# A change to a kernel

A Trainium2 kernel in raw Bass. Each change is traced through the code before it is run; then its result is given, and at the end why.

## The inputs

The reference program's inputs, by name, type and shape:

~~~text
L0_attn_a_x: float32 [8, 1024, 256]
L0_attn_a_in_proj_w: float32 [1024, 256]
L0_attn_a_in_proj_b: float32 [1024]
L0_attn_a_conv_w: float32 [512, 1, 4]
L0_attn_a_conv_b: float32 [512]
L0_attn_a_x_proj_w: float32 [32, 512]
L0_attn_a_x_proj_b: float32 [32]
L0_attn_a_dt_proj_w: float32 [512, 512]
L0_attn_a_dt_proj_b: float32 [512]
L0_attn_a_A_log: float32 [512, 16]
L0_attn_a_D_param: float32 [512]
L0_attn_a_out_proj_w: float32 [256, 512]
L0_attn_a_out_proj_b: float32 [256]
L0_attn_a_norm_alpha: float32 [256]
L0_attn_a_norm_bias: float32 [256]
L0_attn_a_in_norm_alpha: float32 [256]
L0_attn_a_in_norm_bias: float32 [256]
L0_attn_b_Wq: float32 [256, 256]
L0_attn_b_bq: float32 [256]
L0_attn_b_Wk: float32 [256, 256]
L0_attn_b_bk: float32 [256]
L0_attn_b_Wv: float32 [256, 256]
L0_attn_b_bv: float32 [256]
L0_attn_b_Wo: float32 [256, 256]
L0_attn_b_bo: float32 [256]
L0_ffn_router_w: float32 [16, 256]
L0_ffn_router_b: float32 [16]
L0_ffn_expert_w: float32 [16, 256, 256]
~~~

## The kernel

This version passes the check below. Parts that the changes do not touch are left out, as marked.

~~~python
import math
from contextlib import ExitStack
import concourse.bass as bass
from concourse import mybir
NB, L, D = 8, 1024, 256
E, N, TAPS = 512, 16, 4
P = 128
NT = L // P
NTILES = NB * NT
KD, EB = D // P, E // P
CH = 16
NC = P // CH
SL = CH + 1
ST = EB * N
# ... lines 15 to 18 left out
RB = 32
X, TOPK = 16, 6
# ... lines 21 to 23 left out
AHEAD = 64
def build(nc, dram, out):
    f32, bf16 = mybir.dt.float32, mybir.dt.bfloat16
    ALU, ACT, AX = mybir.AluOpType, mybir.ActivationFunctionType, mybir.AxisListType
    ctx = ExitStack()
    with ctx:
        def sb(name, shape, dt=f32):
            return ctx.enter_context(nc.sbuf_tensor(name, shape, dt))
        def sig(name):
            return ctx.enter_context(nc.semaphore(name))
# ... lines 34 to 52 left out
        be_row = sb("be_row", [P, D])
# ... lines 54 to 62 left out
        zr = [sb(f"zr{k}", [P, ST, P]) for k in range(2)]
        hb = [sb(f"hb{k}", [P, ST, SL]) for k in range(2)]
# ... lines 65 to 67 left out
        xt = [sb(f"xt{k}", [P, D]) for k in range(2)]
        x1b = [sb(f"x1b{k}", [P, D]) for k in range(2)]
        xn = sb("xn", [P, D])
# ... lines 71 to 73 left out
        yg = sg
        sz = [sb(f"sz{k}", [P, EB, P]) for k in range(2)]
        xcv = [sb(f"xcv{k}", [P, EB, P]) for k in range(2)]
# ... lines 77 to 82 left out
        u = [sb(f"u{k}", [P, EB, P]) for k in range(2)]
        bcv = sb("bcv", [RB, P])
        st = sb("st", [P, 4, 6])
        mv = sb("mv", [P, 4, 2])
        r1a = [sb(f"r1a{k}", [P, 1]) for k in range(2)]
        r1b = [sb(f"r1b{k}", [P, 1]) for k in range(2)]
# ... lines 89 to 96 stand in the diff
        mxn = sb("mxn", [P, D])
        mxT = [sb(f"mxT{k}", [P, KD, P]) for k in range(2)]
        macc = [sb(f"macc{k}", [P, D]) for k in range(2)]
        mst = sb("mst", [P, 6])
        mmv = sb("mmv", [P, 2])
# ... lines 102 to 104 left out
        ex = sb("ex", [P, X + 2])
# ... lines 106 to 109 left out
        bias = prod[:].rearrange("p a b c -> p (a b c)")[:, 0:3 * P + D + EB]
        left = prod[:].rearrange("p a b c -> p (a b c)")[:, 1024:1024 + 3 * P + D]
        big = [t[:].rearrange("p a b -> p (a b)") for t in zr]
        AW = KD * L
# ... lines 114 to 116 left out
        r1, r2 = (half_major(1, n) for n in range(2))
# ... lines 118 to 121 left out
        ac = sb("ac", [P, 50])
        TG = 512
        NG = L // TG
# ... lines 125 to 127 left out
        def x_rows(n):
            return rows_of((hb, sz + u)[n // NT % 2], n % NT)
        def x3_rows(n):
            return rows_of((bbc, cbc)[n // NT % 2], n % NT)
        F0, F1, YP, G0, G1 = (ctx.enter_context(nc.psum_tensor(f"ps{k}", [P, 512], f32)) for k in range(5))
        trio = ctx.enter_context(nc.psum_tensor("ps_dA", [P, 3 * 512], f32))
# ... lines 134 to 140 stand in the diff
        GM, YT = (G0,), G1
        G4 = (G0, G1, F0, F1)
        XP = 512 - P
        QUAD = (BC, YP, F0, F1)
        s_w2, s_win, s_heavy = sig("s_w2"), sig("s_win"), sig("s_heavy")
# ... lines 146 to 156 stand in the diff
        act_x = ("ln", "rs", "nmr", "xn", "xTs", "ex")
        pe_x = ("xT", "lg", "mm")
        sp_x = ("o_even", "o_odd")
        dve_a = ("st", "mv", "xn", "qk1", "qk2", "hm", "cv", "qs", "ks", "s1", "s2", "hn", "cw", "cs", "cc", "mx", "nm",
                 "rs", "rl", "v", "kvm", "og", "x2", "x3")
        act_a = ("ln", "rn", "xTs", "pjs", "l1", "r1", "l2", "r2", "sa", "e", "kvs")
# ... lines 163 to 166 left out
        M = {n: sig("m_" + n) for n in dve_m + act_m + pool_m + pe_m + sp_m}
        R = {n: sig("x_" + n) for n in dve_x + act_x + pe_x + sp_x}
        R["o"] = (R["o_even"], R["o_odd"])
        A["x"] = (A["x_even"], A["x_odd"])
        def head_start(eng, *groups):
            for d, names in groups:
                for n in names:
                    eng.sem_inc(d[n], AHEAD)
# ... lines 175 to 179 left out
        def pipeline(eng, step, first=4):
            edge = {-2: "LF", -1: "LFG", 0: "LFGS", 1: "LFGSB", 2: "LFGSBX", NTILES - 3: "FGSBXY",
# ... lines 182 to 191 left out
        def products_done(eng, i, c):
            eng.wait_ge(M["prodp"], AHEAD + i * NC + c + 1)
# ... lines 194 to 201 left out
        def late_pair(s):
            q = LATE.index(s)
            return (NTILES - 2, X // 2 - HELD + q) if q < HELD else (NTILES - 1, q - HELD)
        def in_time(i, p):
            return not (isinstance(i, int) and i == NTILES + 1 and p >= X // 2 - HELD)
        F2 = (F0, YP)
        def early_tile(i, c, back=0):
            if not isinstance(i, int) or i < NTILES:
                return None
            n = (i - NTILES - 1) * NC + c + EARLY - back
            return n if 0 <= n < NT else None
        def norm_bank(n):
            return (F2 if n < NT else (F0, F1))[n % 2]
        def routed(b, t):
            n = (b - 1) * NT + t + 1
# ... lines 217 to 222 stand in the diff
            half, at, w = t0 // HT, t0 % HT, s1 - s0
            return (prod[:].rearrange("p n t e -> p e n t")[:, :, :, at:at + w],
                    hb[c % 2][:].rearrange("p (e n) s -> p e n s", e=EB)[:, :, :, s0:s1],
                    cbc[half][:, :, at:at + w].rearrange("p (e n) s -> p e n s", e=1).broadcast_to([P, EB, N, w]))
        block = ctx.enter_context(nc.Block())
        x2d, bcd = dram["x2d"], dram["bcd"]
        @block.sync
        def _(sp):
# ... lines 231 to 233 left out
            sp.wait_ge(M["xn"], AHEAD)
            sp.dma_start(xt[0][:], flat_tile(dram["x"], 0)).then_inc(M["x"], 16)
            sp.dma_start(bias, dram["biases"]).then_inc(s_bias, 16)
# ... lines 237 to 241 left out
            def passed():
                sp.sem_inc(s_passed, 1)
            def spread_rows(k, w, h):
                return bcd[k, h, w].partition_broadcast(P)
            def step(i, k, stages):
                if "S" in stages:
                    sp.wait_ge(M["bt"], AHEAD + i * NC)
                    sp.dma_start(bbc[1][:], spread_rows(k, 0, 1)).then_inc(M["bb1"], 16)
                if "B" in stages:
                    sp.wait_ge(M["x1"], AHEAD + i - 1)
                    sp.dma_start(xt[1][:], flat_tile(dram["x"], i - 1)).then_inc(M["xr"], 16)
# ... lines 253 to 255 left out
                if "L" in stages:
                    sp.wait_ge(M["xn"], AHEAD + i + 3)
                    sp.dma_start(xt[0][:], flat_tile(dram["x"], i + 3)).then_inc(M["x"], 16)
                if "G" in stages:
                    sp.wait_ge(M["bcv"], AHEAD + i + 2)
                    sp.dma_start(bcd[1 - k].rearrange("h w n t -> (w n) h t"),
                                 bcv[:].rearrange("r (h t) -> r h t", h=2)).then_inc(M["bcd"], 16)
                    sp.wait_ge(M["bcd"], AHEAD + (i + 2) * 16)
                    passed()
                    sp.wait_ge(M["bt"], AHEAD + i * NC + HC)
# ... lines 266 to 270 left out
                if "Y" in stages:
                    sp.wait_ge(R["ac"], AHEAD + (i - 2) * (X + 1))
# ... lines 273 to 290 left out
            for b in range(NB + 1):
# ... lines 292 to 294 left out
                for n in range(max(b - 1, 0) * NT, b * NT):
                    sp.wait_ge(R["ac"], AHEAD + (n + NTILES + 1) * (X + 1))
                    sp.dma_start(flat_tile(out, n), macc[n % 2][:]).then_inc(R["o"][n % 2], 16)
            for k in range(2):
                sp.wait_ge(R["o"][k], AHEAD + NTILES * 16)
        @block.gpsimd
        def _(g):
            head_start(g, (M, pool_m))
            TT = nc.gpsimd.tensor_tensor
# ... lines 304 to 306 left out
            def product(i, k, c):
                g.wait_ge(M["scan"], AHEAD + i * NC + c + 1)
                g.wait_ge(M["y"], AHEAD + i * 4 + c // QC - 1)
                if c == 0:
                    g.wait_ge(M["cc0"], AHEAD + (i + 1) * 16)
                    multiply(c, 1, CH).then_inc(M["prodp"], 1)
                elif c == HC:
                    multiply(c, 0, 1)
                    g.wait_ge(M["cc1"], AHEAD + (i + 1) * 16)
                    multiply(c, 1, CH).then_inc(M["prodp"], 1)
                elif c < NC - 1:
                    multiply(c, 0, CH).then_inc(M["prodp"], 1)
                else:
                    multiply(c, 0, CH)
            def last_product(i):
                g.wait_ge(M["hs"], AHEAD + i + 1)
                multiply(NC - 1, CH, SL).then_inc(M["prodp"], 1)
            def inputs(i, k, c):
# ... lines 325 to 327 left out
                g.wait_ge(M["sq"], AHEAD + i * NC + c - 1)
                g.wait_ge(M["st0"], AHEAD + i * NC + c - 1)
                t0, half = c * CH, c // HC
                TT(hb[c % 2][:].rearrange("p (e n) s -> p e n s", e=EB)[:, :, :, 1:SL],
                   u[k][:, :, t0:t0 + CH].rearrange("p e (n s) -> p e n s", n=1).broadcast_to([P, EB, N, CH]),
                   bbc[half][:, :, t0 - half * HT:t0 - half * HT + CH].rearrange("p (e n) s -> p e n s", e=1)
                   .broadcast_to([P, EB, N, CH]), ALU.mult).then_inc(M["bt"], 1)
            def extra(i, k, c, stages):
                if c == 1 and "G" in stages:
                    g.wait_ge(M["ldt"], AHEAD + i + 2)
                    g.wait_ge(M["xcv"], AHEAD + i + 2)
                    TT(u[1 - k][:], dt[:], xcv[1 - k][:], ALU.mult).then_inc(M["u"], 1)
                if c == 3 and "G" in stages:
                    g.wait_ge(M["ss"], AHEAD + i + 2)
                    g.wait_ge(M["yg"], AHEAD + (i if "B" in stages else 0))
                    TT(sz[1 - k][:], zt[:], sg[:], ALU.mult).then_inc(M["sz"], 1)
                if c == 5 and "F" in stages:
# ... lines 345 to 350 stand in the diff
                        product(i, k, c)
                    extra(i, k, c, stages)
                    if c == NC - 1 and "S" in stages:
                        last_product(i)
                    if c < NC - 2 and "S" in stages:
                        inputs(i, k, c + 2)
                    if c >= NC - 2 and "G" in stages:
                        inputs(i + 1, 1 - k, c + 2 - NC)
            g.wait_ge(s_w, 16 * len(resident))
            pipeline(g, step)
        @block.scalar
        def _(a):
# ... lines 363 to 368 stand in the diff
            a.wait_ge(s_setup, 2)
            def decays(i, k, lo, hi):
                if lo == 0:
                    a.wait_ge(M["ldt"], AHEAD + i + 1)
                    a.wait_ge(M["dA"], AHEAD + (i - 1) * NC)
                for s in range(lo, hi):
                    last = act(zr[k][:, s, :], dt[:, s // N, :], ACT.Relu, bias=10.0, scale=aneg[:, s:s + 1])
                if hi == ST:
                    last.then_inc(M["zr"], 1)
            def exponentials(i, k, c):
                if c == 0:
                    a.wait_ge(M["zr"], AHEAD + i + 1)
                a.wait_ge(M["scan"], AHEAD + i * NC + c)
                act(dA3[:, :, 1:SL], zr[k][:, :, c * CH:(c + 1) * CH], ACT.Exp, bias=-10.0).then_inc(M["dA"], 1)
            def squares(i, c):
# ... lines 384 to 398 stand in the diff
                act(yT[:], YT[:, half * D:(half + 1) * D], ACT.Copy).then_inc(M["yt"], 1)
            def route_norm(n):
                a.wait_ge(R["mv"], AHEAD + n + 1)
                act(ms[:, 0:1], mmv[:, 1:2], ACT.Ln, bias=1e-5).then_inc(R["ln"], 1)
                a.wait_ge(R["ln"], AHEAD + n + 1)
                act(ms[:, 1:2], ms[:, 0:1], ACT.Exp, scale=-0.5).then_inc(R["rs"], 1)
                a.wait_ge(R["nmm"], AHEAD + n + 1)
                a.wait_ge(R["rs"], AHEAD + n + 1)
                act(ms[:, 14:15], ms[:, 13:14], ACT.Identity, scale=ms[:, 1:2]).then_inc(R["nmr"], 1)
            def route_norm2(n, x):
                a.wait_ge(R["nmr"], AHEAD + n + 1)
                a.wait_ge(R["xT"], AHEAD + n)
                act(mxn[:], x, ACT.Identity, bias=ms[:, 14:15], scale=ms[:, 1:2]).then_inc(R["xn"], 1)
# ... lines 412 to 415 left out
            def route_init(n, k, x, stored):
                a.wait_ge(R["router"], AHEAD + n * ROUTER + 8)
                stored()
                a.wait_ge(R["ac"], AHEAD + n * (X + 1))
                act(macc[k][:], x, ACT.Identity, bias=ms[:, 12:13]).then_inc(R["ac"], 1)
            def route_exp(n):
                a.wait_ge(R["nm"], AHEAD + n + 1)
                act(ex[:, 0:X], lgt[:], ACT.Exp, bias=ms[:, 2:3], accum_out=ms[:, 3:4]).then_inc(R["ex"], 1)
# ... lines 424 to 431 left out
            def norm_scale(n):
                k = n % 2
                ln_exp()
                a.wait_ge(A["mv"], AHEAD + n + 1)
                act(sc[:, 2 * k:2 * k + 1], mv[:, k, 1:2], ACT.Ln, bias=1e-5).then_inc(A["ln"], 1)
                a.wait_ge(A["ln"], AHEAD + n + 1)
                act(sc[:, 2 * k + 1:2 * k + 2], sc[:, 2 * k:2 * k + 1], ACT.Exp, scale=-0.5).then_inc(A["rn"], 1)
# ... lines 439 to 443 left out
            def step(i, k, stages):
                L_, F, G_, S_, B, X_ = (n in stages for n in "LFGSBX")
                kept = None
                if k == 0:
                    kept = (NT // 2 - 1 if (i + 2) % NT == 0 else 0) if isinstance(i, int) else i // 2 % (NT // 2)
                for c in range(NC):
                    if early_tile(i, c) is not None:
                        norm_scale(early_tile(i, c))
                    if early_tile(i, c, 1) is not None:
                        norm_copy(early_tile(i, c, 1))
                    if c == 0 and F:
                        a.wait_ge(M["nx"], AHEAD + i + 3)
                        a.wait_ge(M["xnT"], AHEAD + i + 2)
# ... lines 457 to 475 stand in the diff
                        route_norm(i - 2)
                    if c == 0 and F:
                        a.wait_ge(M["xnT"], AHEAD + i + 3)
                        a.wait_ge(M["z"], AHEAD + i + 2)
                        for j in range(KD):
                            act(xnT[:, j, :], F0[:, j * P:(j + 1) * P], ACT.Identity, bias=be_in[:, j:j + 1],
                                scale=ga_in[:, j:j + 1]).then_inc(M["xnTs"], 1)
                    if c == 1:
                        if isinstance(i, int) and i == -2:
                            a.wait_ge(s_zero, 1)
                        if F:
                            a.wait_ge(M["conv"], AHEAD + i + 2)
                            history, ends = xin[:, :, 0:TAPS - 1], xin[:, :, P:]
                            if kept is None:
                                act(history, ends, ACT.Copy).then_inc(M["carry"], 1)
                            else:
                                act(history, ends, ACT.Identity, scale=carry[:, bass.ds(kept, 1)]).then_inc(M["carry"], 1)
                        if X_:
                            route_copy(i - 2, k, F1)
                    if c == 2 and G_:
                        a.wait_ge(M["zb"], AHEAD + i + 2)
                        a.wait_ge(M["xcv"], AHEAD + i + 2)
                        a.wait_ge(M["op"], AHEAD + (i if B else 0))
                        act(sg[:], zt[:], ACT.Exp, scale=-1.0).then_inc(M["ez"], 1)
                        a.wait_ge(M["ez"], AHEAD + i + 2)
                        act(sg[:], sg[:], ACT.Ln, bias=1.0).then_inc(M["lz"], 1)
                        a.wait_ge(M["lz"], AHEAD + i + 2)
                        act(sg[:], sg[:], ACT.Exp, scale=-1.0).then_inc(M["ss"], 1)
# ... lines 504 to 516 stand in the diff
                            act(dtt[:], dtt[:], ACT.Exp).then_inc(M["edt"], 1)
                            a.wait_ge(M["edt"], AHEAD + i + 3)
                            a.wait_ge(M["u"], AHEAD + (i + 2 if G_ else 0))
                            act(dt[:], dtt[:], ACT.Ln, bias=1.0).then_inc(M["ldt"], 1)
                        if X_ and in_time(i, X // 2 - 1):
                            route_init(i - 2, k, x1b[k][:], lambda: a.wait_ge(R["o"][k], AHEAD + (i - 2 - k) * 8))
                    if G_ and c < NC - 1:
# ... lines 524 to 526 left out
                    if c == 5 and S_:
                        copy_sums(i, 0)
                    if c == 4 and F:
                        a.wait_ge(M["xcc"], AHEAD + i + 3)
                        a.wait_ge(M["sz"], AHEAD + (i + 2 if G_ else 0))
                        act(sg[:], xc[:], ACT.Exp, scale=-1.0).then_inc(M["ex"], 1)
                        a.wait_ge(M["ex"], AHEAD + i + 3)
                        act(sg[:], sg[:], ACT.Ln, bias=1.0).then_inc(M["lx"], 1)
                        a.wait_ge(M["lx"], AHEAD + i + 3)
                        act(sg[:], sg[:], ACT.Exp, scale=-1.0).then_inc(M["sx"], 1)
            step(-3, 1, "L")
# ... lines 538 to 541 left out
            def log_of(b, m, dst, mmd, done, c0):
# ... lines 543 to 546 left out
                act(dst[:, j, g], QUAD[m][:], ACT.Ln, bias=ac[:, c0 + j:c0 + j + 1]).then_inc(A[done], 1)
            def reciprocal_of(b, m, dst, ready, done):
# ... lines 549 to 551 left out
                act(dst[:, j, g], dst[:, j, g], ACT.Exp, scale=-1.0).then_inc(A[done], 1)
            def attend(b, s):
                if s < 12:
                    w, (j, g) = s // 4, group(s % 4)
                    a.wait_ge(A["pj"], AHEAD + b * 12 + s + 1)
                    o, bias = (qa, ka, va)[w][:, j, g], b_qkv[:, w, j:j + 1]
                    if w < 2:
                        sigmoid(o, QUAD[s % 4][:], bias=bias, accum_out=ac[:, s:s + 1]).then_inc(A["pjs"], 1)
                    else:
                        act(o, QUAD[s % 4][:], ACT.Identity, bias=bias).then_inc(A["pjs"], 1)
# ... lines 562 to 616 left out
        def _(pe):
# ... lines 618 to 628 left out
            def sums_back(i, half):
                pe.wait_ge(M["yt"], AHEAD + i * 2 + half + 1)
# ... lines 631 to 634 left out
            def route(n, k, bank):
                pe.wait_ge(R["xn"], AHEAD + n + 1)
# ... lines 637 to 645 left out
            def experts_mm(n, k, lo, hi, banks, fresh=False):
                for p in range(lo, hi):
                    r = p - len(banks) + (0 if p >= len(banks) else X // 2)
                    if fresh and p < len(banks):
                        pe.wait_ge(R["ac"], AHEAD + n * (X + 1))
                    else:
                        pe.wait_ge(R["ac"], AHEAD + n * (X + 1) + 2 * r + 3 - (0 if p >= len(banks) else X + 1))
# ... lines 653 to 658 left out
            def skip(i, k):
                for e in range(EB):
                    last = mm(YP[:].rearrange("p (t e) -> p e t", e=EB)[:, e, :], ddp[:, e, :], xcv[k][:, e, :], start=(e == 0),
                              stop=False)
                last.then_inc(M["sk"], 1)
            def transposes(n):
                pe.wait_ge(A["xn"], AHEAD + n + 1)
                pe.wait_ge(A["xTs"], AHEAD + n - 1)
                for j in range(KD):
                    last = nc.tensor.transpose(norm_bank(n)[:, j * P:(j + 1) * P], xn[:, j * P:(j + 1) * P], ident[:])
                last.then_inc(A["xT"], 1)
            def step(i, k, stages):
                F, S_, B, X_, Y = (n in stages for n in "FSBXY")
                if isinstance(i, int) and i == 1:
                    pe.wait_ge(s_w2, 16 * len(rows))
                def pair(c):
                    if c < 7 and Y and in_time(i, c + 1):
                        experts_mm(i - 3, 1 - k, c + 1, c + 2, GM)
                    if c == 7 and X_ and not (isinstance(i, int) and i == NTILES + 1):
                        experts_mm(i - 2, k, 0, 1, GM)
                for c in range(NC):
# ... lines 680 to 686 stand in the diff
                    if c == 0 and F:
                        pe.wait_ge(M["xn"], AHEAD + i + 3)
                        pe.wait_ge(M["dtb"], AHEAD + i + 2)
                        pe.wait_ge(R["router"], AHEAD + (i - 2) * ROUTER)
                        for j in range(KD):
                            last = nc.tensor.transpose(F0[:, j * P:(j + 1) * P], xn[:, j * P:(j + 1) * P], ident[:])
                        last.then_inc(M["xnT"], 1)
                    if c == 1:
                        if B:
                            sums_back(i - 1, 1)
                        if isinstance(i, int) and i == -2:
                            pe.wait_ge(s_win, 16)
                        if F:
                            pe.wait_ge(M["xnTs"], AHEAD + (i + 3) * KD)
# ... lines 701 to 705 left out
                        if X_:
                            pe.wait_ge(M["bcv"], AHEAD + min_tiles(i + 2, stages))
                            route(i - 2, k, F1)
                    if c == 2:
                        if B:
                            pe.wait_ge(M["yg"], AHEAD + i)
# ... lines 712 to 717 left out
                    if c == 3 and S_:
                        sum_states(i, 0)
                    if c == 4 and F:
                        if isinstance(i, int) and i == -2:
                            pe.wait_ge(s_zero, 4)
                        pe.wait_ge(M["xib"], AHEAD + i + 3)
# ... lines 724 to 731 left out
                    if c == 4 and F:
                        if X_:
                            pe.wait_ge(R["lgb"], AHEAD + i - 1)
                        pe.wait_ge(M["bcv"], AHEAD + i + 2)
                        add_bias(F1, b_z)
                        for m in range(EB):
                            for j in range(KD):
                                last = mm(F1[:, m * P:(m + 1) * P], w_in[:, j, (EB + m) * P:(EB + m + 1) * P],
# ... lines 740 to 746 stand in the diff
                        sum_states(i, 1)
                    if c == 6 and F:
                        if isinstance(i, int) and i == -2:
                            pe.wait_ge(s_heavy, 16 * len(heavy))
                        pe.wait_ge(M["xcv"], AHEAD + i + 3)
                        pe.wait_ge(M["zb"], AHEAD + i + 3)
                        for e in range(EB):
                            last = mm(F1[0:RB, XP:XP + P], w_xp[:, e, :], xcv[k][:, e, :], start=(e == 0),
                                      stop=(e == EB - 1))
                        last.then_inc(M["bc"], 1)
                        pe.wait_ge(M["xcc"], AHEAD + i + 3)
                        add_bias(F0, b_dt)
                        for m in range(EB):
                            for e in range(EB):
                                last = mm(F0[:, m * P:(m + 1) * P], w_dt[:, e, m * P:(m + 1) * P], xcv[k][:, e, :],
                                          start=False, stop=(m == EB - 1 and e == EB - 1))
                        last.then_inc(M["dtp"], 1)
                    if c == 7 and S_:
# ... lines 765 to 844 left out
            def slot(b, t, p):
                n = (b - 1) * NT + t
                if b == 0 and t * (X // 2) + p in LATE:
                    m, q = late_pair(t * (X // 2) + p)
                    if t * (X // 2) + p == LATE[0]:
                        pe.wait_ge(R["ac"], AHEAD + m * (X + 1) + 2 * q + 1)
                        pe.wait_ge(M["yt"], AHEAD + NTILES * 2)
# ... lines 852 to 864 left out
        def _(v):
            V = nc.vector
            TT, TS, STT = V.tensor_tensor, V.tensor_scalar, V.scalar_tensor_tensor
            head_start(v, (M, dve_m), (R, dve_x), (A, dve_a))
            V.memset(c_eps6[:], 1e-6)
            V.memset(ones[:], 1.0)
            V.memset(ex[:, X:X + 2], -1.0)
            V.memset(dA3[:, :, 0:1], 0.0).then_inc(s_setup, 1)
            v.wait_ge(s_w, 16 * len(resident))
            v.wait_ge(s_aexp, 1)
            TS(aneg[:], aneg[:], -1.0, None, ALU.mult).then_inc(s_setup, 1)
            def settle():
                v.sem_inc(s_settle, 1)
# ... lines 878 to 881 left out
            def scan(i, k, c):
                q = i * NC + c
                cur = hb[c % 2]
                v.wait_ge(M["dA"], AHEAD + q + 1)
                v.wait_ge(M["bt"], AHEAD + q + 1)
                v.wait_ge(M["st0"], AHEAD + q)
                states = cur[:].rearrange("p a b -> p (a b)")
                V.tensor_tensor_scan(states, dA, states, 0.0, ALU.mult,
                                     ALU.add).then_inc(M["scan"], 1)
            def reduce(i, c):
# ... lines 892 to 898 stand in the diff
                v.wait_ge(M["ne"], AHEAD + q + 1)
                products_done(v, i, c - 1)
                last = cur[:, :, CH:SL].rearrange("p (e n) s -> p e (n s)", e=EB)
                factor = nf.rearrange("p (e t) -> p e t", t=1).broadcast_to([P, EB, N])
                STT(nxt[:, :, 0:1].rearrange("p (e n) s -> p e (n s)", e=EB), factor, top, last, ALU.min, ALU.mult)\
                    .then_inc(M["st0"], 1)
                if c == NC - 1:
                    STT(last, factor, 1.0, last, ALU.min, ALU.mult).then_inc(M["hs"], 1)
            def route_norm1(n, x):
                V.bn_stats(mst[:], x).then_inc(R["st"], 1)
                v.wait_ge(R["st"], AHEAD + n + 1)
                settle()
                V.bn_aggr(mmv[:], mst[:]).then_inc(R["mv"], 1)
                v.wait_ge(R["mv"], AHEAD + n + 1)
                v.wait_ge(R["nmr"], AHEAD + n)
                TS(ms[:, 13:14], mmv[:, 0:1], -1.0, None, ALU.mult).then_inc(R["nmm"], 1)
            def route_logits(n, bank):
                v.wait_ge(R["lg"], AHEAD + n + 1)
                TT(lgt[:], bank[:, D:D + X], rb_row[:], ALU.add).then_inc(R["lgb"], 1)
            def route_scores(n):
                v.wait_ge(R["lgb"], AHEAD + n + 1)
                settle()
                V.max(mx8[:], lgt[:]).then_inc(R["router"], 1)
                v.wait_ge(R["router"], AHEAD + n * ROUTER + 1)
                TS(ms[:, 2:3], mx8[:, 0:1], -1.0, None, ALU.mult).then_inc(R["nm"], 1)
            def beside_mamba(n):
                return not isinstance(n, int) or n < NTILES - 2
            def route_step(n, step):
                if step == 0:
                    v.wait_ge(R["ex"], AHEAD + n + 1)
                    settle()
                    V.max(t8[:], ex[:, 0:X]).then_inc(R["router"], 1)
                elif step == 1:
                    v.wait_ge(R["router"], AHEAD + n * ROUTER + 2)
                    V.memset(t8[:, TOPK:8], -1.0).then_inc(R["router"], 1)
                elif step == 2:
                    V.tensor_reduce(ms[:, 5:6], t8[:, 0:TOPK], AX.X, ALU.add).then_inc(R["router"], 1)
                elif step == 3:
                    v.wait_ge(R["router"], AHEAD + n * ROUTER + 4)
                    TS(ms[:, 6:7], ms[:, 3:4], 1e-10, ms[:, 5:6], ALU.mult, ALU.add).then_inc(R["router"], 1)
                elif step == 4:
                    v.wait_ge(R["router"], AHEAD + n * ROUTER + 5)
                    TS(ms[:, 7:8], ms[:, 6:7], 1e-10, ms[:, 5:6], ALU.mult, ALU.max).then_inc(R["router"], 1)
                elif step == 5:
                    v.wait_ge(R["router"], AHEAD + n * ROUTER + 6)
                    V.reciprocal(ms[:, 8:10], ms[:, 6:8]).then_inc(R["router"], 1)
                elif step == 6:
                    v.wait_ge(R["router"], AHEAD + n * ROUTER + 7)
                    TS(ms[:, 12:13], ms[:, 5:6], ms[:, 8:9], 1e-10, ALU.mult, ALU.mult).then_inc(R["router"], 1)
# ... lines 948 to 956 left out
            def route_gate(n, k):
                v.wait_ge(R["router"], AHEAD + n * ROUTER + 10)
                TS(gate[k][:], selp_p if beside_mamba(n) else selp[:], ms[:, 9:10], None, ALU.mult).then_inc(R["router"], 1)
            def expert_sums(n, k, lo, hi, banks):
                if lo == 0:
                    v.wait_ge(R["router"], AHEAD + (n + 1) * ROUTER)
                for e in range(lo, hi):
                    v.wait_ge(R["mm"], AHEAD + n * 8 + e // 2 + 1)
                    v.wait_ge(R["ac"], AHEAD + n * (X + 1) + 1 + e)
                    STT(macc[k][:], banks[(e // 2) % len(banks)][:, (e % 2) * D:(e % 2 + 1) * D], gate[k][:, e:e + 1], macc[k][:],
                        ALU.mult, ALU.add).then_inc(R["ac"], 1)
            def columns(first, last):
                return ac[:, first:last]
            def sums(n):
                k = n % 2
                v.wait_ge(A["x"][n // NT % 2], AHEAD + (n // NT // 2 + 1) * NT * 16)
                V.bn_stats(st[:, k, :], x_rows(n)).then_inc(A["st"], 1)
            def moments(n):
# ... lines 975 to 977 left out
                V.bn_aggr(mv[:, k, :], st[:, k, :]).then_inc(A["mv"], 1)
            def norm(n):
# ... lines 980 to 982 left out
                TS(xn[:], x_rows(n), mv[:, k, 0:1], sc[:, 2 * k + 1:2 * k + 2], ALU.subtract, ALU.mult).then_inc(A["xn"], 1)
            def step(i, k, stages):
                L_, F, G_, S_, B, X_, Y = (n in stages for n in "LFGSBXY")
                if isinstance(i, int):
# ... lines 987 to 989 left out
                if isinstance(i, int) and i == 1:
# ... lines 991 to 998 left out
                def start(c):
                    if S_:
                        scan(i, k, c)
                    behind_scan(c)
                def behind_scan(c):
                    expert(c)
                    if early_tile(i, c) is not None:
                        sums(early_tile(i, c))
# ... lines 1007 to 1016 stand in the diff
                if G_:
                    v.wait_ge(M["bc"], AHEAD + i + 2)
                    v.wait_ge(M["bcd"], AHEAD + (i + 1) * 16)
                    TS(bcv[:], F1[0:RB, XP:XP + P], b_xp[:], None, ALU.add).then_inc(M["bcv"], 1)
                halfway(0)
                if X_:
                    v.wait_ge(M["x1"], AHEAD + i - 1)
                    route_norm1(i - 2, x1b[k][:])
# ... lines 1025 to 1027 left out
                if B:
                    v.wait_ge(M["yb"], AHEAD + i * 2)
                    v.wait_ge(M["ldt"], AHEAD + (i + 2 if G_ else NTILES))
                    v.wait_ge(M["sz"], AHEAD + i)
                    v.wait_ge(M["xcv"], AHEAD + (i + 2 if G_ else NTILES))
                    TT(yg[:], YP[:].rearrange("p (t e) -> p e t", e=EB), sz[1 - k][:], ALU.mult).then_inc(M["yg"], 1)
# ... lines 1034 to 1036 left out
                if B:
                    v.wait_ge(M["op"], AHEAD + i)
                    v.wait_ge(M["xr"], AHEAD + i * 16)
                    STT(closing, xt[1][:], r1b[1 - k][:], YP[:, 0:D], ALU.mult, ALU.add).then_inc(M["o2"], 1)
                    v.wait_ge(M["o2"], AHEAD + i)
                    V.bn_stats(st[:, 2, :], closing).then_inc(M["st3"], 1)
                    v.wait_ge(M["st3"], AHEAD + i)
# ... lines 1044 to 1062 stand in the diff
                halfway(3)
                if X_:
                    route_scores(i - 2)
                if F:
                    v.wait_ge(M["xi"], AHEAD + i + 3)
# ... lines 1068 to 1081 stand in the diff
                if F:
                    v.wait_ge(M["conv"], AHEAD + i + 3)
                    v.wait_ge(M["xcv"], AHEAD + i + 2)
                    TS(xc[:], bank4(F0), -40.0, None, ALU.max).then_inc(M["xcc"], 1)
                end(4)
                start(5)
# ... lines 1088 to 1090 left out
                if F:
                    v.wait_ge(M["z"], AHEAD + i + 3)
                    v.wait_ge(M["sz"], AHEAD + (i + 2 if G_ else 0))
                    TS(zt[:], bank4(F1), -40.0, None, ALU.max).then_inc(M["zb"], 1)
                if L_:
                    v.wait_ge(M["x"], AHEAD + (i + 4) * 16)
                    V.bn_stats(st[:, 0, :], xt[0][:]).then_inc(M["st1"], 1)
                end(5)
                start(6)
                if L_:
                    v.wait_ge(M["st1"], AHEAD + i + 4)
                    settle()
                    V.bn_aggr(mv[:, 0, :], st[:, 0, :]).then_inc(M["mv1"], 1)
# ... lines 1104 to 1115 stand in the diff
                    v.wait_ge(M["xn"], AHEAD + i + 3)
                    V.reciprocal(sc[:, 7:8], sc[:, 6:7]).then_inc(M["sx1"], 1)
                    v.wait_ge(M["sx1"], AHEAD + i + 4)
                    TS(sc[:, 13:14], mv[:, 0, 0:1], sc[:, 7:8], -1.0, ALU.mult, ALU.mult).then_inc(M["nx"], 1)
                start(7)
                halfway(7)
                if F:
                    v.wait_ge(M["dtp"], AHEAD + i + 3)
                    v.wait_ge(M["ldt"], AHEAD + (i + 2 if G_ else 0))
                    TS(dtt[:], bank4(F0), DT_TOP, DT_BOTTOM, ALU.min, ALU.max).then_inc(M["dtb"], 1)
                if F:
                    v.wait_ge(M["dtb"], AHEAD + i + 3)
# ... lines 1128 to 1132 left out
            step(-3, 1, "L")
            V.memset(hb[0][:, :, 0:1], 0.0)
            V.memset(xin[:], 0.0)
            V.memset(carry[:, 0:NT // 2 - 1], 1.0)
            V.memset(carry[:, NT // 2 - 1:], 0.0).then_inc(s_zero, 1)
            for dst, w in ((dcw, cw[:].rearrange("p e t -> p (e t)")), (ddp, dpar[:])):
                for m in range(dst.shape[1]):
                    last = TS(dst[:, m, :], ident[:], w[:, m:m + 1], None, ALU.mult)
# ... lines 1141 to 1143 left out
            V.tensor_copy(split[:], bias).then_inc(s_split, 1)
            v.wait_ge(s_split, 1)
            TT(left, bias[:, 0:3 * P + D], rows_of_split, ALU.subtract).then_inc(s_split, 1)
            v.wait_ge(s_split, 2)
            V.tensor_copy(rows_of_split[64:P, :], left[64:P, :]).then_inc(s_split, 1)
            v.wait_ge(s_split, 3)
# ... lines 1150 to 1156 stand in the diff
            def group(m):
                return m // NG, slice(m % NG * TG, (m % NG + 1) * TG)
            def head_masks(b, first, order, done):
                for m, c in enumerate(order):
                    TS(mats[:, first + m, :], hmask, columns(c, c + 1), None, ALU.mult).then_inc(A[done], 1)
            def weighted(b, ms_, src, dst, ready, done, c0):
                for m in ms_:
                    j, g = group(m)
                    v.wait_ge(A[ready], AHEAD + b * 4 + m + 1)
                    STT(dst[:, j, g], src[:, j, g], 1.0, dst[:, j, g], ALU.mult, ALU.mult,
                        accum_out=columns(c0 + m, c0 + m + 1)).then_inc(A[done], 1)
            def attend(b, s):
                if s == 9:
                    v.wait_ge(A["pjs"], AHEAD + b * 12 + 8)
                    V.tensor_reduce(columns(8, 12), columns(0, 8).rearrange("p (a g) -> p a g", g=NG), AX.X, ALU.add)\
                        .then_inc(A["qk1"], 1)
                    v.wait_ge(A["qk1"], AHEAD + b + 1)
                    TS(columns(12, 16), columns(8, 12), 1e-6, None, ALU.add).then_inc(A["qk2"], 1)
                    v.wait_ge(A["qk2"], AHEAD + b + 1)
                    head_masks(b, 0, (14, 15, 12, 13), "hm")
                if s == 13:
                    v.wait_ge(A["cv0"], AHEAD + b + 1)
                    V.tensor_copy(columns(16, 20), M1[:, 0:4]).then_inc(A["cv"], 1)
                if s in (17, 18):
                    weighted(b, (0, 1) if s == 17 else (2, 3), qa, r1, "r1", "qs", 20)
                if s in (20, 21):
                    weighted(b, (0, 1) if s == 20 else (2, 3), ka, r2, "r2", "ks", 24)
                if s == 22:
                    v.wait_ge(A["qs"], AHEAD + (b + 1) * 4)
                    v.wait_ge(A["ks"], AHEAD + (b + 1) * 4)
                    V.tensor_reduce(columns(28, 32), columns(20, 28).rearrange("p (a g) -> p a g", g=NG), AX.X, ALU.add)\
                        .then_inc(A["s1"], 1)
                    v.wait_ge(A["s1"], AHEAD + b + 1)
                    TS(columns(32, 36), columns(28, 32), 1e-6, None, ALU.add).then_inc(A["s2"], 1)
                    v.wait_ge(A["s2"], AHEAD + b + 1)
                    head_masks(b, 4, (34, 35, 32, 33), "hn")
                if s == 24:
                    v.wait_ge(A["cw0"], AHEAD + b + 1)
                    V.tensor_copy(columns(36, 40), M1[:, 0:4]).then_inc(A["cw"], 1)
                if s in (25, 26):
                    for m in (0, 1) if s == 25 else (2, 3):
# ... lines 1198 to 1200 left out
                        TS(xTa[:, j, g], QUAD[m][:], columns(38 + j, 39 + j), 1.0, ALU.add, ALU.min).then_inc(A["cs"], 1)
                if s == 27:
                    v.wait_ge(A["cs"], AHEAD + (b + 1) * 4)
                    TS(xTa, xTa, -1.0, None, ALU.max).then_inc(A["cc"], 1)
# ... lines 1205 to 1323 left out
~~~

## The check

Each version is built for the chip and then run in the instruction-level simulator with its race detector on. The run must end, and the outputs must be finite and agree with the reference within bounds. A version can fail by a data race, a semaphore race, a deadlock, NaN or inf, wrong values, a read of memory that it has not written, or a refusal by the build. The simulator fills memory that was never written with NaN and refuses most reads of bytes that still belong to an earlier tile.

## Change 1, to the kernel above

~~~diff
--- before.py
+++ after.py
@@ -89,8 +89,8 @@
         carry = sb("carry", [P, NT // 2])
         sc = sb("sc", [P, 16])
         sq = sb("sq", [P, ST])
-        nrs = sb("nrs", [P, EB])
-        nrl = sb("nrl", [P, EB])
+        nrs = sb("nrs", [P, EB + 2])
+        nrl = sb("nrl", [P, EB + 2])
         zt = sb("zt", [P, EB, P])
         bo_row = zt[:, 0:KD, :].rearrange("p a b -> p (a b)")
         mxt = x1b
@@ -134,7 +134,8 @@
         BC, M1, M0 = (trio[:, b * 512:(b + 1) * 512] for b in range(3))
         dA = trio[:, 0:ST * SL]
         dA3 = dA.rearrange("p (a s) -> p a s", s=SL)
-        nf = trio[:, ST * SL + 16:ST * SL + 16 + EB]
+        roots = trio[:, ST * SL + 16:ST * SL + 16 + EB + 2]
+        nf = roots[:, 0:EB]
         rest_p, selp_p = F0[:, 0:X + 2], F0[:, 32:32 + X]
         closing = YP[:, 0:D]
         G = (G0, G1)
@@ -146,11 +147,11 @@
         s_bias, s_split = sig("s_bias"), sig("s_split")
         s_w, s_setup, s_aexp, s_zero = sig("s_w"), sig("s_setup"), sig("s_aexp"), sig("s_zero")
         s_settle, s_passed = sig("s_settle"), sig("s_passed")
-        dve_m = ("st1", "mv1", "vp", "den", "sx1", "nx", "keep", "xib", "zb", "xcc", "bcv", "dtb", "scan", "nr",
-                 "st0", "hs", "yg", "o2", "st3", "mv3", "vc3", "se3", "r3", "o3", "o4", "x1")
-        act_m = ("xn", "carry", "lnp", "r1", "qs", "xnTs", "ez", "lz", "ss", "ex", "lx", "sx", "edt", "ldt", "zr", "dA", "sq", "nl",
-                 "ne", "ln3", "sd3", "yt")
-        pool_m = ("sz", "xcv", "u", "bt", "prodp")
+        dve_m = ("st1", "mv1", "den", "sx1", "nx", "keep", "xib", "zb", "xcc", "bcv", "dtb", "scan", "nr",
+                 "st0", "hs", "yg", "o2", "st3", "mv3", "vc3", "se3", "r3", "o3", "o4", "qs", "r1", "ev")
+        act_m = ("xn", "carry", "xnTs", "ez", "lz", "ss", "ex", "lx", "sx", "edt", "ldt", "zr", "dA", "sq", "nl",
+                 "ne", "el", "ee", "yt")
+        pool_m = ("sz", "xcv", "u", "bt", "prodp", "x1")
         pe_m = ("sk", "xnT", "xi", "z", "conv", "bc", "dtp", "y", "yb", "op")
         sp_m = ("x", "xr", "bcd", "bb0", "bb1", "cc0", "cc1")
         dve_x = ("st", "mv", "nmm", "lgb", "nm", "router", "ac")
@@ -217,6 +218,13 @@
             return n if 0 <= n < NTILES else None
         def flat(t):
             return t[:].rearrange("p a b -> p (a b)")
+        def extra_roots(c, stages):
+            if c == 6 and "L" in stages:
+                return 2
+            return 1 if (c == 3 and "B" in stages) else 0
+        EDGES = [(-3, 6), (-2, 6), (-1, 6), (NTILES, 3)]
+        def edge_of(i, c):
+            return EDGES.index((i, c)) if isinstance(i, int) and (i, c) in EDGES else None
         QUARTER_ENDS = (2, 4, 6, 7)
         def states_product(c, s0, s1):
             t0 = c * CH + s0 - 1
@@ -345,6 +353,9 @@
                     g.wait_ge(M["sx"], AHEAD + i + 3)
                     g.wait_ge(M["sk"], AHEAD + (i + 1 if "S" in stages else 0))
                     TT(xcv[k][:], xc[:], sg[:], ALU.mult).then_inc(M["xcv"], 1)
+                if c == 7 and "B" in stages:
+                    g.wait_ge(M["o4"], AHEAD + i)
+                    TT(x1b[1 - k][:], x1b[1 - k][:], xt[1][:], ALU.add).then_inc(M["x1"], 1)
             def step(i, k, stages):
                 for c in range(NC):
                     if "S" in stages:
@@ -363,6 +374,8 @@
             act = nc.scalar.activation
             nc.scalar.preload_act_table_set("natural_log_exp_and_others")
             head_start(a, (M, act_m), (R, act_x), (A, act_a))
+            for _ in range(12):
+                a.sem_inc(s_passed, 1)
             a.wait_ge(s_w, 16 * len(resident))
             a.wait_ge(s_setup, 1)
             act(aneg[:], aneg[:], ACT.Exp).then_inc(s_aexp, 1)
@@ -384,15 +397,21 @@
                 q = i * NC + c
                 a.wait_ge(M["scan"], AHEAD + q + 1)
                 act(sq[:], hb[c % 2][:, :, CH:SL].rearrange("p a b -> p (a b)"), ACT.Square).then_inc(M["sq"], 1)
-            def norms(i, c):
+            def norms(i, c, more):
                 q = i * NC + c
                 a.wait_ge(M["nr"], AHEAD + q + 1)
-                act(nrl[:], nrs[:], ACT.Ln, bias=1e-12).then_inc(M["nl"], 1)
+                act(nrl[:, 0:EB + more], nrs[:, 0:EB + more], ACT.Ln, bias=1e-30).then_inc(M["nl"], 1)
                 a.wait_ge(M["nl"], AHEAD + q + 1)
                 a.wait_ge(M["st0"], AHEAD + q)
                 if c == 0:
                     a.wait_ge(M["hs"], AHEAD + i)
-                act(nf, nrl[:], ACT.Exp, scale=-0.5, bias=math.log(10.0)).then_inc(M["ne"], 1)
+                act(roots[:, 0:EB + more], nrl[:, 0:EB + more], ACT.Exp, scale=-0.5, bias=math.log(10.0)).then_inc(M["ne"], 1)
+            def edge_norms(n, more):
+                a.wait_ge(M["ev"], AHEAD + n + 1)
+                act(nrl[:, EB:EB + more], nrs[:, EB:EB + more], ACT.Ln, bias=1e-30).then_inc(M["el"], 1)
+                a.wait_ge(M["el"], AHEAD + n + 1)
+                act(roots[:, EB:EB + more], nrl[:, EB:EB + more], ACT.Exp, scale=-0.5, bias=math.log(10.0))\
+                    .then_inc(M["ee"], 1)
             def copy_sums(i, half):
                 a.wait_ge(M["y"], AHEAD + i * 4 + 2 * half + 2)
                 a.wait_ge(M["yb"], AHEAD + i * 2 + half)
@@ -457,19 +476,18 @@
                         act(xn[:], xt[0][:], ACT.Identity, bias=sc[:, 13:14], scale=sc[:, 7:8]).then_inc(M["xn"], 1)
                     if c == 1 and X_:
                         route_norm2(i - 2, x1b[k][:])
-                    if c == 3 and B:
-                        a.wait_ge(M["vc3"], AHEAD + i)
-                        act(sc[:, 9:10], sc[:, 8:9], ACT.Ln).then_inc(M["ln3"], 1)
-                        a.wait_ge(M["ln3"], AHEAD + i)
-                        act(sc[:, 10:11], sc[:, 9:10], ACT.Exp, scale=0.5).then_inc(M["sd3"], 1)
                     if S_:
                         squares(i, c)
                     if S_ and c < NC - 1:
                         exponentials(i, k, c + 1)
                     elif G_ and c == NC - 1:
+                        if not S_:
+                            a.wait_ge(M["r1"], AHEAD + 3)
                         exponentials(i + 1, 1 - k, 0)
                     if S_:
-                        norms(i, c)
+                        norms(i, c, extra_roots(c, stages))
+                    elif edge_of(i, c) is not None:
+                        edge_norms(edge_of(i, c), extra_roots(c, stages))
                     if c == 0 and B:
                         copy_sums(i - 1, 1)
                     if c == 0 and X_:
@@ -504,13 +522,6 @@
                     if c == 3:
                         if X_:
                             route_exp(i - 2)
-                    if c == 6 and L_:
-                        a.wait_ge(M["vp"], AHEAD + (i + 4) * 2)
-                        act(sc[:, 2:4], sc[:, 0:2], ACT.Ln).then_inc(M["lnp"], 1)
-                        a.wait_ge(M["lnp"], AHEAD + i + 4)
-                        act(sc[:, 4:6], sc[:, 2:4], ACT.Exp, scale=0.5).then_inc(M["qs"], 1)
-                        a.wait_ge(M["keep"], AHEAD + (i + 2 if G_ else 0))
-                        act(r1a[1 - k][:], sc[:, 2:3], ACT.Exp, scale=-0.5).then_inc(M["r1"], 1)
                     if c == 7:
                         if F:
                             a.wait_ge(M["dtb"], AHEAD + i + 3)
@@ -680,7 +691,7 @@
                     if early_tile(i, c, 1) is not None:
                         if early_tile(i, c, 1) == 0:
                             pe.wait_ge(M["dtb"], AHEAD + NTILES)
-                            pe.wait_ge(M["x1"], AHEAD + NTILES)
+                            pe.wait_ge(M["o4"], AHEAD + NTILES)
                         transposes(early_tile(i, c, 1))
                     if c == 0 and B:
                         sum_states(i - 1, 3)
@@ -740,7 +751,7 @@
                                           xnT[:, j, :], start=False, stop=(m == EB - 1 and j == KD - 1))
                         last.then_inc(M["z"], 1)
                     if c == 4 and S_:
-                        pe.wait_ge(M["x1"], AHEAD + (i if B else 0))
+                        pe.wait_ge(M["o4"], AHEAD + (i if B else 0))
                         pe.wait_ge(M["xcv"], AHEAD + i + 1)
                         skip(i, k)
                     if c == 5 and S_:
@@ -892,7 +903,7 @@
                 q = i * NC + c
                 v.wait_ge(M["sq"], AHEAD + q + 1)
                 v.wait_ge(M["nl"], AHEAD + q)
-                V.tensor_reduce(nrs[:], sq[:].rearrange("p (e n) -> p e n", e=EB), AX.X, ALU.add).then_inc(M["nr"], 1)
+                V.tensor_reduce(nrs[:, 0:EB], sq[:].rearrange("p (e n) -> p e n", e=EB), AX.X, ALU.add).then_inc(M["nr"], 1)
             def bound(i, c, top=1.0):
                 q = i * NC + c
                 cur, nxt = hb[c % 2], hb[(c + 1) % 2]
@@ -1007,10 +1018,16 @@
                         moments(early_tile(i, c))
                     if early_tile(i, c, 1) is not None:
                         norm(early_tile(i, c, 1))
+                def root_input(c, o, x, s1, s2, op1, op2):
+                    last = TS(o, x, s1, s2, op1, op2)
+                    if edge_of(i, c) is not None:
+                        last.then_inc(M["ev"], 1)
                 def halfway(c):
                     if S_:
                         reduce(i, c)
                 def end(c):
+                    if edge_of(i, c) is not None:
+                        v.wait_ge(M["ee"], AHEAD + edge_of(i, c) + 1)
                     if S_:
                         bound(i, c, 1.0 if c < NC - 1 or fresh is None else carry[:, bass.ds(fresh, 1)])
                 start(0)
@@ -1044,19 +1061,14 @@
                     settle()
                     V.bn_aggr(mv[:, 2, :], st[:, 2, :]).then_inc(M["mv3"], 1)
                     v.wait_ge(M["mv3"], AHEAD + i)
-                    TS(sc[:, 8:9], mv[:, 2, 1:2], D / (D - 1.0), 1e-19, ALU.mult, ALU.max).then_inc(M["vc3"], 1)
+                    TS(nrs[:, EB:EB + 1], mv[:, 2, 1:2], 0.01 * D / (D - 1.0), 1e-21, ALU.mult, ALU.max).then_inc(M["vc3"], 1)
+                    if edge_of(i, 3) is not None:
+                        v.wait_ge(M["vc3"], AHEAD + i)
+                        v.sem_inc(M["ev"], 1)
                     STT(closing, closing, mv[:, 2, 0:1], ga_row[:], ALU.subtract, ALU.mult).then_inc(M["o3"], 1)
                 end(2)
                 if S_:
                     scan(i, k, 3)
-                if B:
-                    v.wait_ge(M["sd3"], AHEAD + i)
-                    TS(sc[:, 11:12], sc[:, 10:11], 1e-6, None, ALU.add).then_inc(M["se3"], 1)
-                    v.wait_ge(M["se3"], AHEAD + i)
-                    V.reciprocal(sc[:, 12:13], sc[:, 11:12]).then_inc(M["r3"], 1)
-                    v.wait_ge(M["r3"], AHEAD + i)
-                    v.wait_ge(M["o3"], AHEAD + i)
-                    STT(closing, closing, sc[:, 12:13], be_row[:], ALU.mult, ALU.add).then_inc(M["o4"], 1)
                 behind_scan(3)
                 if X_:
                     route_logits(i - 2, F1)
@@ -1068,14 +1080,21 @@
                     v.wait_ge(M["carry"], AHEAD + i + 3)
                     TT(xin[:, :, TAPS - 1:], bank4(F0), bias4(b_in[:]), ALU.add).then_inc(M["xib"], 1)
                 end(3)
-                start(4)
+                if B:
+                    TS(sc[:, 11:12], roots[:, EB:EB + 1], nrs[:, EB:EB + 1], 1e-6, ALU.mult, ALU.add).then_inc(M["se3"], 1)
+                    v.wait_ge(M["se3"], AHEAD + i)
+                    V.reciprocal(sc[:, 12:13], sc[:, 11:12]).then_inc(M["r3"], 1)
+                if S_:
+                    scan(i, k, 4)
+                if B:
+                    v.wait_ge(M["r3"], AHEAD + i)
+                    v.wait_ge(M["o3"], AHEAD + i)
+                    v.wait_ge(R["ac"], AHEAD + (i - 3) * (X + 1) + 1)
+                    STT(x1b[1 - k][:], closing, sc[:, 12:13], be_row[:], ALU.mult, ALU.add).then_inc(M["o4"], 1)
+                behind_scan(4)
                 router(0, 2)
                 halfway(4)
                 router(2, 3)
-                if B:
-                    v.wait_ge(M["o4"], AHEAD + i)
-                    v.wait_ge(R["ac"], AHEAD + (i - 3) * (X + 1) + 1)
-                    TT(x1b[1 - k][:], closing, xt[1][:], ALU.add).then_inc(M["x1"], 1)
                 if G_:
                     v.wait_ge(M["r1"], AHEAD + i + 2)
                     V.tensor_copy(r1b[1 - k][:], r1a[1 - k][:]).then_inc(M["keep"], 1)
@@ -1104,12 +1123,14 @@
                 router(5, 6)
                 if L_:
                     v.wait_ge(M["mv1"], AHEAD + i + 4)
-                    TS(sc[:, 0:1], mv[:, 0, 1:2], 1e-5, None, ALU.add).then_inc(M["vp"], 1)
-                    TS(sc[:, 1:2], mv[:, 0, 1:2], D / (D - 1.0), 1e-30, ALU.mult, ALU.max).then_inc(M["vp"], 1)
+                    TS(nrs[:, EB:EB + 1], mv[:, 0, 1:2], 1e-5, 0.01, ALU.add, ALU.mult)
+                    root_input(6, nrs[:, EB + 1:EB + 2], mv[:, 0, 1:2], 0.01 * D / (D - 1.0), 1e-32, ALU.mult, ALU.max)
                 halfway(6)
                 router(6, 7)
                 end(6)
                 if L_:
+                    TT(sc[:, 4:6], roots[:, EB:EB + 2], nrs[:, EB:EB + 2], ALU.mult).then_inc(M["qs"], 1)
+                    TS(r1a[1 - k][:], roots[:, EB:EB + 1], 0.01, None, ALU.mult).then_inc(M["r1"], 1)
                     v.wait_ge(M["qs"], AHEAD + i + 4)
                     TS(sc[:, 6:7], sc[:, 4:5], 1e-6, sc[:, 5:6], ALU.mult, ALU.add).then_inc(M["den"], 1)
                     v.wait_ge(M["den"], AHEAD + i + 4)
@@ -1150,7 +1171,7 @@
             TT(left[96:P, :], left[96:P, :], rows_of_split[96:P, :], ALU.subtract).then_inc(s_split, 1)
             v.wait_ge(s_split, 4)
             V.tensor_copy(rows_of_split[96:P, :], left[96:P, :]).then_inc(s_zero, 1)
-            for _ in range(72):
+            for _ in range(45):
                 settle()
             v.wait_ge(s_zero, 4)
             pipeline(v, step)
~~~

### Trace

1. Hunks in order.
- `nrs`, `nrl` grow from EB=4 to 6 columns.
- `roots` is trio columns 1104..1109, with `nf` its first four.
- Semaphores: `vp`, `lnp`, `ln3`, `sd3` go. `ev`, `el`, `ee` come. `qs`, `r1` move to DVE and `x1` to Pool.
- `extra_roots`, `EDGES`, `edge_of` are new.
- Pool gains an x1b += xt[1] at c=7.
- ACT gains 12 `s_passed` increments, a `more` width in `norms`, bias 1e-30, `edge_norms`, and a wait on `r1`. Two Ln/Exp blocks leave.
- PE swaps two `x1` waits for `o4`.
- DVE: `reduce` writes nrs[:, 0:EB]; `root_input` is new; `end` waits `ee`; `vc3` writes nrs[:, 4]; `se3`/`r3`/`o4` move past end(3); the c=6 block is rewritten; 72 settles become 45.

2. Space and names. Each buffer grows 8 bytes a partition. Semaphores: five old names leave the DVE/ACT lists for good or by move, and the total falls by one (four out, three in). Each list is head-started by its new owner, so `x1` begins at 64 from Pool, as its waits expect. `s_passed` and `s_settle` have no wait in the printed lines.

3. PSUM placement. ST*SL = 64*17 = 1088, and 1088+16+6 = 1110, below 1536. dA ends at 1088, so there is no overlap, but bank 2 of trio holds dA columns 1024..1087 as well as `roots`. Bank sharing between ACT writes and the new DVE reads needs a check (step 6).

4. Arithmetic. ACT gives 10/sqrt(y). With y = 0.01·v, that is 100/sqrt(v). `roots*nrs` = sqrt(v), matching old `sd3` and `qs`; `roots*0.01` = 1/sqrt(v+1e-5), matching old `r1`. Zero variance: y=1e-32, root about 1e16, product about 1e-16, finite, and 1e-6·sc4 is added later. A zero state norm gives 1e16, and bound's `ALU.min` with `top` caps it. ln(10)+34.5 is far from exp overflow. The Trainium skill's page on ScalarE activation LUTs allows an immediate bias, so 1e-30 is legal on the chip; how the builder holds it is not printed, and other odd constants appear the same way.

5. Is nrs[:, 4:6] written before ACT reads it? Trips:
- i=-3, c=6: two TS, the second increments `ev` to 65; `edge_norms(0, 2)` waits 65; DVE `end(6)` waits `ee` 65.
- i=-2, -1: 66 and 67.
- i=0, c=6, stages LFGS: the TS pair carries no increment, but `halfway(6)` reduces after it and increments `nr`; `norms` waits `nr`. VectorE is strict FIFO, as the skill's PSUM page states, and the passing setup likewise hangs memsets on a last increment. Ordered.
- Middle i, c=3: `vc3` TS is before end(2); nr(3) comes from halfway(3), later. `more`=1 reads column 4 only.
- i=0, c=3: no B, more=0, so no unwritten column is read.
- i=NTILES, c=3: no S. DVE waits `vc3` at 64+NTILES, which counts one per B step from i=1, so it equals the count; then `ev` becomes 68 and `edge_norms(3,1)` waits 68. The earlier `ev` values were already seen through `ee`.

Overwrites of column 4: c=2 of the next step follows DVE's wait on `ne`/`ee` of c=6, which follows ACT's Ln. The c=6 write follows `ne` of c=3. DVE's own reads of nrs after its own TS (se3, TT) stand behind `ne` or `ee`, so the same-engine read-after-write goes through a semaphore.

6. Bank 2 traffic. Could ACT write dA or roots while DVE reads roots[:, 4:6]?
- After end(3), se3 reads roots[4]. ACT's exponentials for c=4 preceded norms(3). The next, for c=5, follows squares(4), which waits scan(4), issued after se3 on the FIFO. The scan's completion is behind the read.
- After end(6), TT and r1a read. The next ACT write, exponentials(i+1,0), waits scan(7), issued later. norms(7) waits nr(7).
- i=-1: no scan orders this. `a.wait_ge(M["r1"], AHEAD + 3)` does: r1 rises at -3, -2, -1, to 67, and the TT precedes the r1a TS. Closed by that very line.
- i=-3, -2: no exponentials; the next roots write waits `ev`, issued after the reads.
- i=NTILES: the edge write waits `ev`, after the last bound. No ACT trio write in the printed stage lines comes beside the read.

7. Operands. TT on DVE takes one PSUM and one SBUF tensor. se3 takes a PSUM tensor with an SBUF pointer scalar. STT into x1b reads closing from PSUM only. The Pool TT takes x1b and xt[1], both SBUF. Legal.

8. r1a. DVE writes r1a[1-k] at c=6. The dropped `keep` wait guarded the copy r1b from r1a; now DVE's own `st1` wait at c=6, on the c=5 bn_stats, covers that copy, issued earlier, at c=4. Its wait on r1, 64+i+2, is met by the write of step i-2, same parity. In the new TT, sc[:, 4:6] is awaited through `qs` before den.

9. x1b handoff. DVE STT writes x1b[1-k] after `R["ac"]` at (i-3)*17+1, meaning route_init(i-3) has read the old tile. Pool waits `o4` 64+i, adds xt[1], increments x1 to 64+i. Readers: DVE at i+1 waits x1 at 64+i; ACT's route_norm2 comes through `nmr` behind that. SP reloads xt[1] in step i+1 after x1 at 64+i, so Pool's read is done. xt[1] arrival reaches Pool by `xr`, then o2, o4. At i=NTILES, `extra` stands outside the S condition, so the add still runs.

10. Closing bank. PE's skip into YP waited for x1, the last reader; the last reader is now the o4 STT, and both waits name it. Step `NTILES`, for transposes, does too. Leaving `x1` there would have tied PE at c=4 to Pool at c=7, whose c=5 work waits `sk`; the change avoids that cycle.

11. Deadlock. DVE's ac wait now precedes expert(4) of step i, yet route_init(i-3) ran in ACT's step i-1 and needs only sums of tile i-4, issued by DVE in step i-1. o4 needs scan(4), which needs bt from Pool c=2 and dA from ACT c=3: neither waits o4. ACT's norms(3) needs halfway(3), ahead of end(3). Edge steps: DVE raises `ev` before waiting `ee`, and ACT reaches edge_norms in its c=6 or c=3 trip with only earlier-chunk waits before it. Pool's o4 wait at c=7 is on a DVE chunk-4 event. No cycle.

12. sc columns. Early tiles use sc[0:4] through norm_scale; the new code uses 4..7 and 11..13. mv[:, 2] is read by the vc3 TS and o3 only, as printed. Left-out lines that might wait on x1 or use xt[1] cannot be judged.

13. Weighing. No fault was found. The riskiest new access is DVE's read of roots[:, 4:6] in a bank that ACT fills with dA, above all at i=-1, closed by `a.wait_ge(M["r1"], AHEAD + 3)`; second is Pool's add into x1b, closed by `g.wait_ge(M["o4"], AHEAD + i)`. The remaining doubt lies in unseen lines and the new 1e-30 bias. The forecast is that the version passes.

Verdict before the run: it passes the check (chance of passing: 83 in 100).

### Result

The version passed the check. It also gave the right result on a Trainium2 chip.

## Why change 1 passed

A near version failed with a data race:

~~~text
RaceCondition: Single-core race (core 0)
READ(nrs) without proper synchronization with prior op WRITE(nrs) which is DVE instruction #8, but this READ is only synchronized with DVE instructions through #7.
Prior Instruction I-12286 : DVE TensorScalarPtr wait:S[m_mv1]>=65 out=[dt.float32@nrs_set+4:[[6, 128], [1, 1]]] in=[dt.float32@mv_set+1:[[8, 128], [1, 1]], 0.00001, 0.01] op0=AluOpType.add reverse0=False op1=AluOpType.mult reverse1=False apply_transpose=False is_tensor_scalar_addr=False is_scalar_tensor_tensor=False is_tensor_tensor_scan=False negate_second_output=False 
[cut]
~~~

From that version to this one (the hunks that bear on the fault; 3 others are left out):

~~~diff
--- before.py
+++ after.py
@@ -1015,7 +1019,8 @@
                     if early_tile(i, c, 1) is not None:
                         norm(early_tile(i, c, 1))
-                def edge_values(c):
+                def root_input(c, o, x, s1, s2, op1, op2):
+                    last = TS(o, x, s1, s2, op1, op2)
                     if edge_of(i, c) is not None:
-                        v.sem_inc(M["ev"], 1)
+                        last.then_inc(M["ev"], 1)
                 def halfway(c):
                     if S_:
@@ -1058,4 +1063,7 @@
                     v.wait_ge(M["mv3"], AHEAD + i)
                     TS(nrs[:, EB:EB + 1], mv[:, 2, 1:2], 0.01 * D / (D - 1.0), 1e-21, ALU.mult, ALU.max).then_inc(M["vc3"], 1)
+                    if edge_of(i, 3) is not None:
+                        v.wait_ge(M["vc3"], AHEAD + i)
+                        v.sem_inc(M["ev"], 1)
                     STT(closing, closing, mv[:, 2, 0:1], ga_row[:], ALU.subtract, ALU.mult).then_inc(M["o3"], 1)
                 end(2)
@@ -1063,5 +1071,4 @@
                     scan(i, k, 3)
                 behind_scan(3)
-                edge_values(3)
                 if X_:
                     route_logits(i - 2, F1)
@@ -1118,6 +1125,5 @@
                     v.wait_ge(M["mv1"], AHEAD + i + 4)
                     TS(nrs[:, EB:EB + 1], mv[:, 0, 1:2], 1e-5, 0.01, ALU.add, ALU.mult)
-                    TS(nrs[:, EB + 1:EB + 2], mv[:, 0, 1:2], 0.01 * D / (D - 1.0), 1e-32, ALU.mult, ALU.max)
-                edge_values(6)
+                    root_input(6, nrs[:, EB + 1:EB + 2], mv[:, 0, 1:2], 0.01 * D / (D - 1.0), 1e-32, ALU.mult, ALU.max)
                 halfway(6)
                 router(6, 7)
~~~

The easiest place to break is the handoff of `nrs[:, EB:EB + 2]` from DVE to ACT in steps without a scan, where no `nr` increment follows. In step -3, two TS instructions write columns 4 and 5, then `edge_norms` waits `M["ev"]` at 65 and takes the Ln. `root_input` keeps it right: `last.then_inc(M["ev"], 1)` sits on the second TS. Its completion also covers the first, since the Vector queue is in order.

The near version ended with `edge_values(6)`, a bare `v.sem_inc(M["ev"], 1)`. Its message names the first TS (wait `m_mv1`>=65, output `nrs` column 4) as DVE #8, with the read ordered only through #7. The reader is cut off; it is likely the Ln in `edge_norms`. The deciding rule comes from the message and from the Trainium skill's PSUM page: a sequencer-only increment can fire before earlier engine instructions complete, so the increment belongs on the producer or on a later compute instruction of its queue, or behind a wait on the producer's completion or an explicit drain.

At (`NTILES`, 3) the bare increment stays, but `v.wait_ge(M["vc3"], AHEAD + i)` now stands before it.

Change 1 also has `a.wait_ge(M["r1"], AHEAD + 3)`, which orders ACT's dA write in step -1 after DVE's reads of `roots`. The printed hunks do not show whether the near version had it, and no run without it alone is shown.

The trace in hindsight. The forecast was right. Step 5 decided it: "the second increments `ev` to 65", and at `NTILES` the DVE waits `vc3` before `ev` becomes 68. Those are the handoffs that the printed hunks change between the racing version and this one, though the trace does not say that a bare `sem_inc` would have failed there.

Step 11 is false in "needs only sums of tile i-4": `route_init` also waits `R["router"]` at `AHEAD + n * ROUTER + 8` and calls `stored()`. Its placing of those sums in step i-1 rests on left-out lines. Step 13 ranks the `roots` reads first; the near run shows the `nrs` handoff was the place that had broken.

The pass settles, for the simulator's check, the doubt over the 1e-30 bias and over unseen uses of `x1` and `xt[1]`; the correct chip run agrees.

To carry over. When a change adds a semaphore handoff of DVE results to another engine, check that the increment sits on the last producing instruction or on a later compute instruction of the Vector queue, or that a bare `sem_inc` stands behind a wait on that producer's completion or an explicit drain. Check first the edge steps, where the usual later increment is absent.
